# A change to a kernel

A Trainium2 kernel in raw Bass. Each change is traced through the code before it is run; then its result is given, and at the end why.

## The inputs

The reference program's inputs, by name, type and shape:

~~~text
x: float32 [1250, 768]
src: int32 [20000]
dst: int32 [20000]
L0_gnn_W1: float32 [1024, 768]
L0_gnn_att_src1: float32 [8, 128]
L0_gnn_att_dst1: float32 [8, 128]
L0_gnn_b1: float32 [1024]
L0_gnn_W2: float32 [768, 1024]
L0_gnn_att_src2: float32 [1, 768]
L0_gnn_att_dst2: float32 [1, 768]
L0_gnn_b2: float32 [768]
L0_mix_ln1_g: float32 [768]
L0_mix_ln1_b: float32 [768]
L0_mix_qkv_w: float32 [768, 2304]
L0_mix_qkv_b: float32 [2304]
L0_mix_w_orf: float32 [12, 64, 384]
L0_mix_proj_w: float32 [768, 768]
L0_mix_proj_b: float32 [768]
L0_mix_ln2_g: float32 [768]
L0_mix_ln2_b: float32 [768]
L0_mix_fc1_w: float32 [768, 3072]
L0_mix_fc1_b: float32 [3072]
L0_mix_fc2_w: float32 [3072, 768]
L0_mix_fc2_b: float32 [768]
L0_ffn_P: float32 [8, 768, 16]
L0_ffn_C: float32 [8, 64, 16]
L0_ffn_W1: float32 [8, 64, 16, 32]
L0_ffn_b1: float32 [8, 64, 32]
L0_ffn_W2: float32 [8, 64, 32, 16]
L0_ffn_b2: float32 [8, 64, 16]
L0_ffn_G1: float32 [128, 256]
L0_ffn_g1b: float32 [256]
L0_ffn_G2: float32 [256, 768]
L0_ffn_g2b: float32 [768]
L1_gnn_W1: float32 [768, 768]
L1_gnn_a_src1: float32 [8, 96]
L1_gnn_a_dst1: float32 [8, 96]
L1_gnn_b1: float32 [768]
L1_gnn_W2: float32 [768, 768]
L1_gnn_a_src2: float32 [1, 768]
L1_gnn_a_dst2: float32 [1, 768]
L1_gnn_b2: float32 [768]
L1_mix_W_qkv: float32 [768, 2304]
L1_mix_W_proj: float32 [768, 768]
L1_mix_b_proj: float32 [768]
L1_mix_gamma: float32 [768]
L1_mix_beta: float32 [768]
L1_mix_random_features: float32 [256, 64]
L1_ffn_w_in: float32 [512, 768]
L1_ffn_g_in: float32 [768]
L1_ffn_w_out: float32 [768, 256]
L1_ffn_g_out: float32 [256]
~~~

## The kernel

This version passes the check below. Parts that the changes do not touch are left out, as marked.

~~~python
from contextlib import ExitStack, contextmanager
import numpy as np
import concourse.bass as bass
from concourse import mybir
F32 = mybir.dt.float32
BF16 = mybir.dt.bfloat16
F32R = mybir.dt.float32r
F16 = mybir.dt.float16
I32 = mybir.dt.int32
I16 = mybir.dt.int16
ACT = mybir.ActivationFunctionType
ALU = mybir.AluOpType
# ... lines 13 to 15 left out
D = 768
NT = 10
TP = N // NT
KB = D // 128
HEADS = 12
HD = D // HEADS
HP = HEADS // 2
CHUNKS = [(0, 512), (512, 512), (1024, N - 1024)]
# ... lines 24 to 29 left out
ES, ER, EM, EH = 8, 16, 64, 32
EJ = EM * EH // 128
NPART = [(0, 0), (1, 0), (0, 1), (1, 1), (2, 0), (0, 2)]
LOGGED = (1, 3, 5, 7)
PLAIN = tuple(t for t in range(NT) if t not in LOGGED)
EXTRA = 128
RELEASED, RELEASED_AT = {}, []
def new_semaphore(nc, name):
    num = min(nc.free_semaphores, key=lambda n: (RELEASED.get(n, -1), n))
    return nc.alloc_semaphore(name, num=num)
class Stage:
    def __init__(self, nc, name):
        self.nc, self.name, self.sems = nc, name, []
# ... lines 43 to 45 left out
    def sb(self, name, shape, dt=F32):
        return self.ctx.enter_context(self.nc.sbuf_tensor(f"{self.name}_{name}", shape, dt))
    def ps(self, name, shape, dt=F32):
        return self.ctx.enter_context(self.nc.psum_tensor(f"{self.name}_{name}", shape, dt))
    def sem(self, name):
        s = new_semaphore(self.nc, f"{self.name}_{name}")
        self.sems.append(s)
        return s
# ... lines 54 to 60 left out
class Chain:
    def __init__(self, eng, sem, base=0):
        self.eng, self.sem, self.base, self.n = eng, sem, base, 0
    def done(self, ins):
        self.n += 1
        return ins.then_inc(self.sem, 1)
    def wait(self):
        self.eng.wait_ge(self.sem, self.base + self.n)
# ... lines 69 to 71 left out
def tokens(ap2d):
    return ap2d.rearrange("(t p) d -> p t d", p=TP)
def move_rows(eng, to, of, sem):
    eng.dma_start(to[0:ROWS], of[0:ROWS]).then_inc(sem, 16)
    eng.dma_start(to[ROWS:TP], of[ROWS:TP]).then_inc(sem, 16)
# ... lines 77 to 84 left out
    for _ in range(n):
        pe.matmul(bank[:, 0:256].rearrange("p (a n) -> p a n", a=2), ident[:], ident[:].unsqueeze(1).to_broadcast([128, 2, 128]),
                  start=True, stop=True)
class Edges:
    COLS, SLOTS = 8, 2
    def __init__(self, nc, sb, keys_d, adj_flat):
        self.nc, self.keys_d, self.adj_flat = nc, keys_d, adj_flat
        self.chunks = EC // self.COLS
        self.zero = sb("edge_zero", [TP, N // 2])
        self.key = sb("edge_key", [TP, EC])
        self.keys = sb("edge_keys", [TP, self.SLOTS, self.COLS * TP])
        self.weight = sb("edge_weight", [TP, TP], BF16)
        self.spare = sb("edge_spare", [TP, 1])
        self.off, self.val = sb("edge_off", [TP, EC], I32), sb("edge_val", [TP, EC])
        self.cleared = new_semaphore(nc, "edge_cleared")
        self.keys_ld = [new_semaphore(nc, f"edge_keys_ld{u}") for u in range(self.SLOTS)]
        self.cleared_n = 0
# ... lines 102 to 115 left out
    def __init__(self, nc, name, sb):
        self.room = sb(f"{name}_room", [128, NT * D])
        self.x = self.room[0:TP, :].rearrange("p (t d) -> p t d", t=NT)
        self.stored, self.stored_n = new_semaphore(nc, f"{name}_stored"), 32 * (NT // 2)
class EdgeCounts:
    def __init__(self, S, edges):
        self.edges, cols = edges, edges.COLS
        self.keys, self.keys_ld = edges.keys, edges.keys_ld
        self.total = S.sb("total", [TP, 2, cols])
        self.offset = S.sb("offset", [TP, 2, cols])
        self.summed, self.placed, self.ready = S.sem("edge_summed"), S.sem("edge_placed"), S.sem("edge_ready")
        self.added = [S.sem("added0"), S.sem("added1")]
        S.sems.append(edges.cleared)
        S.sems.extend(edges.keys_ld)
    def load(self, sp, k, u):
        sp.wait_ge(self.summed, (k - self.edges.SLOTS + 1) * self.edges.COLS)
        self.edges.load_keys(sp, k, u)
    def count(self, dve, k, u, nth):
        edges, cols = self.edges, self.edges.COLS
        own = bass.ds(k * cols, cols)
# ... lines 136 to 182 left out
        x_ld, gains_ld, low_ld, loaded = [S.sem(f"x_ld{g}") for g in range(pairs)], S.sem("gains_ld"), S.sem("low_ld"), S.sem("loaded")
# ... lines 184 to 333 left out
    def __init__(self, nc, name, sb, w_d):
        self.w, self.w_d = sb(f"{name}_w", [128, 2, KB, 128]), w_d
        self.loaded = new_semaphore(nc, f"{name}_first_ld")
    def load(self, sp):
        for k, c in enumerate((0, D)):
            sp.dma_start(self.w[:, k], kblocks(self.w_d)[:, :, c:c + 128]).then_inc(self.loaded, 16)
def performer_stage(nc, name, ident, y_parts, first, w_d, bias_cols, vbias_d, feat_d, per_head, m, scale, eps, out_d, edges=None, late=None, scan=None):
    mb_n = m // 128
    per = 512 // m
# ... lines 343 to 353 left out
    with Stage(nc, name) as S:
# ... lines 355 to 380 left out
        w_ld, w_high, w_split, o_st = S.sem("w_ld"), S.sem("w_high"), S.sem("w_split"), S.sem("o_st")
# ... lines 382 to 396 left out
        with nc.Block(no_gpsimd_drain=True) as block:
# ... lines 398 to 419 left out
                def store(g):
                    sp.wait_ge(o_kept, g * 4 + 5)
                    move_rows(sp, tokens(out_d)[:, :, bass.ds(g * 128, 128)], o[:], o_st)
# ... lines 423 to 465 left out
                def values(i, split):
                    g = i * 2
                    pe.wait_ge(w_split, split)
                    if not isinstance(i, int):
                        pe.wait_ge(exp_done, g * units + 1)
                    for t in range(NT):
                        if t >= 4 and t % 2 == 0:
                            pe.wait_ge(lo_done, g * 6 + 3 + t // 2 - 1)
                        for kb in range(KB):
                            for n, (yp, wp) in enumerate(passes):
                                ins = pe.matmul(wide[0:TP, phi_banks[t // 2], t % 2 * 256:t % 2 * 256 + 256],
                                                y_parts[yp][:, kb, t * TP:(t + 1) * TP], v_parts[wp][:, :, kb, :],
                                                start=(kb == 0 and n == 0), stop=(kb == KB - 1 and n == 2))
                        if t % 2 == 1:
                            ins.then_inc(v_proj, 1)
# ... lines 481 to 640 left out
            def _(dve):
# ... lines 642 to 658 left out
                def keep_values(i, first_bank=0, end=NT // 2):
                    for b in range(first_bank, end):
                        dve.wait_ge(v_proj, i * 5 + b + 1)
                        got = wide[0:TP, phi_banks[b], :].rearrange("p (t x c) -> p t x c", t=2, x=4)
                        to = v[:, 2 * b:2 * b + 2, :, 0:HD]
# ... lines 664 to 800 left out
class Shifts:
    def __init__(self, S, ident, heads, a_s, a_d, mx, a_s08, a_s02, shift_d, tps):
        self.ident, self.heads, self.shift_d, self.tps = ident, heads, shift_d, tps
        self.cols = a_s, a_d, mx, a_s08, a_s02
        self.m = S.sb("m", [TP, heads, NT])
        self.shift = S.sb("shift", [TP, 2, heads, NT])
        self.rows = S.sb("shift_rows", [heads * NT, 2, TP])
        self.chain, self.ready = S.sem("shift_chain"), S.sem("shift_ready")
        self.turned, self.kept, self.stored = S.sem("shift_turned"), S.sem("shift_kept"), S.sem("shift_stored")
    def make(self, dve):
        a_s, a_d, mx, a_s08, a_s02 = self.cols
        m, shift = self.m, self.shift
        steps_done = Chain(dve, self.chain)
        steps_done.done(dve.tensor_tensor(mx[:], mx[:], a_d[:], ALU.add))
        steps_done.done(dve.tensor_scalar(a_s02[:], a_s[:], 0.2, None, ALU.mult))
        steps_done.done(dve.tensor_scalar(a_s08[:], a_s[:], 0.8, None, ALU.mult))
        steps_done.wait()
        steps_done.done(dve.scalar_tensor_tensor(out=m[:], in0=mx[:], scalar=0.2, in1=mx[:], op0=ALU.mult, op1=ALU.max))
        steps_done.wait()
        dve.tensor_tensor(shift[:, 0], a_d[:], m[:], ALU.subtract).then_inc(self.ready, 1)
        dve.scalar_tensor_tensor(out=shift[:, 1], in0=a_d[:], scalar=0.2, in1=m[:],
                                 op0=ALU.mult, op1=ALU.subtract).then_inc(self.ready, 1)
# ... lines 823 to 827 left out
    def keep(self, dve):
        for r in range(2):
            dve.wait_ge(self.turned, r + 1)
            dve.tensor_copy(self.rows[:, r, :], self.tps(r)[0:self.heads * NT, 0:TP]).then_inc(self.kept, 1)
    def store(self, sp):
        sp.wait_ge(self.kept, 2)
        sp.dma_start(self.shift_d[:, 0:self.heads * N].rearrange("r (a n) -> a r n", n=TP), self.rows[:]).then_inc(self.stored, 16)
class FirstShift:
    def __init__(self, nc, name, sh, shift_d):
        self.sh, self.shift_d = sh, shift_d
        self.loaded = [new_semaphore(nc, f"{name}_first_sh_ld{u}") for u in range(2)]
    def load(self, sp):
# ... lines 840 to 849 stand in the diff
    first_of = {t0: p for p, (t0, _) in enumerate(pieces)}
    half = D // 2
    turns = [("a", 0)]
# ... lines 853 to 857 left out
    with Stage(nc, name) as S:
# ... lines 859 to 875 left out
        split, full_ready = S.sem("split"), S.sem("full_ready")
        xn_ld, x_ld = ([S.sem(f"{s}{p}") for p in range(len(pieces))] for s in ("xn_ld", "x_ld"))
        a_ld = [S.sem(f"a_ld{t}") for t in range(NT)]
        w_ld, bias_ld = [S.sem(f"w_ld{kb}") for kb in range(KB)], S.sem("bias_ld")
        centred = S.sem("centred")
        w_high, w_split, a_high, a_split = (S.sem(s) for s in ("w_high", "w_split", "a_high", "a_split"))
        rows_ld, chain = S.sem("rows_ld"), S.sem("chain")
# ... lines 883 to 889 stand in the diff
        shifts = Shifts(S, ident, *shift_of, lambda r: tps[:, r, KB * 128:KB * 128 + 128]) if shift_of is not None else None
        with nc.Block(no_gpsimd_drain=True) as block:
            @block.sync
            def _(sp):
                def load_tiles(to, src_d, sem, p):
                    tiles = slice(*pieces[p])
                    move_rows(sp, to[:, tiles, :], tokens(src_d)[:, tiles, :], sem[p])
                def load_a(t):
                    move_rows(sp, a[:, t, :], attn_d[t * TP:(t + 1) * TP, :], a_ld[t])
                def load_w(kb):
                    sp.dma_start(w[:, kb, :], w_d[kb * 128:(kb + 1) * 128, :]).then_inc(w_ld[kb], 16)
# ... lines 901 to 916 left out
                if shifts is not None:
                    shifts.store(sp)
                load_tiles(h, xn_d, xn_ld, 1)
                sp.wait_ge(w_split, KB)
                load_tiles(x, x_d, x_ld, 1)
                for t in range(5, NT):
                    load_a(t)
                load_tiles(h, xn_d, xn_ld, 2)
                load_tiles(x, x_d, x_ld, 2)
# ... lines 926 to 933 stand in the diff
                        move_rows(sp, tokens(sum_d)[:, t - 1:t + 1, :], late.tiles[:], late.stored)
# ... lines 935 to 942 stand in the diff
                    n = nth[kind, t]
                    if kind == "y":
                        pe.wait_ge(normed, t + 1)
# ... lines 946 to 959 left out
                for t in range(NT):
# ... lines 961 to 965 left out
                    for kb in range(KB):
                        if t == 0:
                            pe.wait_ge(w_split, kb + 1)
# ... lines 969 to 1029 left out
            def _(dve):
# ... lines 1031 to 1063 left out
                def total(t):
# ... lines 1065 to 1068 left out
                    else:
# ... lines 1070 to 1073 left out
                        to = late.tiles[:, t - NT + 2, :] if late is not None and t >= NT - 2 else x[:, t, :]
# ... lines 1075 to 1103 left out
def fc1_stage(nc, ident, yT, w_d, bias_cols, hidden, mask_d, rows_d, mx, next_cols, next_d, counts_d, logs_d):
# ... lines 1105 to 1109 left out
    with Stage(nc, "fc1") as S:
# ... lines 1111 to 1115 left out
        w_ld = [S.sem("w_ld0"), S.sem("w_ld1")]
        bias_ld, w_high, w_split, done, kept = (S.sem(s) for s in ("bias_ld", "w_high", "w_split", "done", "kept"))
        scan = MaxScan(S, mask_d, rows_d, 8, mx, room)
        next_st = S.sem("next_st")
        counts, log, absent = S.sb("counts", [TP, N], I16), S.sb("log", [TP, N]), S.sb("absent", [TP, N])
        counts_ld, at_least_one, absent_set, logged, log_ready, log_st = (S.sem(s) for s in (
            "counts_ld", "at_least_one", "absent_set", "logged", "log_ready", "log_st"))
        with nc.Block(no_gpsimd_drain=True) as block:
            @block.sync
            def _(sp):
                sp.dma_start(bias[:], bias_cols).then_inc(bias_ld, 16)
                def load(g, u):
                    sp.dma_start(w[:, u], kblocks(w_d)[:, :, bass.ds(g * 128, 128)]).then_inc(w_ld[u], 16)
# ... lines 1129 to 1230 left out
class LateSums:
    SLOTS = 4
    def __init__(self, nc, acc):
        self.acc = acc
        self.stored = [new_semaphore(nc, f"late_sums_st{u}") for u in range(self.SLOTS)]
    def wait(self, sp):
        for u in range(self.SLOTS):
            sp.wait_ge(self.stored[u], 32 * len(range(u, NT, self.SLOTS)))
def fc2_stage(nc, hidden, w_d, bias_d, more_bias_d, sum_d, ahead, ident, shift_of, first, late, expert_parts):
    groups = [(0, 4), (4, 3), (7, 3)]
    kb_n = 4 * KB
    steps = [(g, k) for g in range(len(groups)) for k in range(kb_n)]
    WR, HL, AS = 4, 3, LateSums.SLOTS
    wide, half = 4 * TP, D // 2
    with Stage(nc, "fc2") as S:
# ... lines 1246 to 1251 left out
        w_ld = [S.sem(f"w_ld{u}") for u in range(WR)]
        acc_ld = [S.sem(f"acc_ld{u}") for u in range(AS)]
        bias_ld, bias_ready, based, ahead_ld = (S.sem(s) for s in ("bias_ld", "bias_ready", "based", "ahead_ld"))
        w_high, w_split, x_high, x_split, step_done, o_done, summed = (S.sem(s) for s in (
# ... lines 1256 to 1263 left out
        def wait_step(eng, i):
            g, k = steps[i]
            if k == kb_n - 1:
                eng.wait_ge(o_done, sum(groups[g]))
            else:
                eng.wait_ge(step_done, g * (kb_n - 1) + k + 1)
        with nc.Block(no_gpsimd_drain=True) as block:
            @block.sync
            def _(sp):
                def load_acc(t):
                    if t >= AS:
                        sp.wait_ge(stored[t % AS], 32 * (t // AS))
                    move_rows(sp, acc[:, t % AS, :], sum_d[t * TP:(t + 1) * TP, :], acc_ld[t % AS])
                def store(t):
                    sp.wait_ge(summed, t + 1)
                    move_rows(sp, sum_d[t * TP:(t + 1) * TP, :], acc[:, t % AS, :], stored[t % AS])
                for i, (g, k) in enumerate(steps):
                    if i >= WR:
# ... lines 1282 to 1290 stand in the diff
                        move_rows(sp, more[:], row_bcast(more_bias_d, TP), bias_ld)
                    if i == kb_n + WR:
                        sp.wait_ge(x_split, kb_n)
                    if i >= kb_n + WR and i % 4 == 0 and i // 4 - KB - 1 < len(ahead):
                        move_rows(sp, *ahead[i // 4 - KB - 1], ahead_ld)
                    if i == 42:
                        shifts.store(sp)
# ... lines 1298 to 1300 left out
                    if k == 6 and g:
                        for t in range(sum(groups[g - 1]) - groups[g - 1][1], sum(groups[g - 1])):
                            store(t)
# ... lines 1304 to 1306 left out
                for t in range(groups[-1][0], NT):
                    store(t)
                sp.wait_ge(shifts.stored, 16)
                sp.wait_ge(ahead_ld, 32 * len(ahead))
# ... lines 1311 to 1317 stand in the diff
                for i, (g, k) in enumerate(steps):
                    t0, tn = groups[g]
                    u = i % HL
# ... lines 1321 to 1325 left out
                    pe.wait_ge(w_split, i + 1)
# ... lines 1327 to 1343 left out
            def _(act):
                for i, (g, k) in enumerate(steps):
# ... lines 1346 to 1349 left out
                    act.copy(x_hi[:, u, 0:tn * TP], rows_of(g, k)).then_inc(x_high, 1)
                    act.wait_ge(w_ld[i % WR], 16 * (i // WR + 1))
                    act.copy(w_hi[:, u, :], w[:, i % WR, :]).then_inc(w_high, 1)
# ... lines 1353 to 1389 left out
class Counts:
    SLOTS = 3
    def __init__(self, adj_d, mask_d, counts_d):
        self.adj_d, self.mask_d, self.counts_d = adj_d, mask_d, counts_d
def gat_project_stage(nc, name, ident, x_d, k, act_kind, bias_d, w_d, heads, width, asrc_d, adst_d, h, a_s, a_d, rows_d,
                      ahead=(), h_d=None, ternary=None, edges=None, first=None, ready=None):
    kb_n = k // 128
# ... lines 1397 to 1399 left out
    hh = max(heads // 2, 1)
    with Stage(nc, name) as S:
# ... lines 1402 to 1415 left out
        ahead_ld, h_st = S.sem("ahead_ld"), S.sem("h_st")
# ... lines 1417 to 1419 left out
        if ready is None:
            w_ld = [S.sem(f"w_ld{u}") for u in range(ws)]
        else:
            w_ld = ready[1].loaded
            S.sems.extend(w_ld)
        w_high, w_split, x_high = S.sem("w_high"), S.sem("w_split"), S.sem("x_high")
# ... lines 1426 to 1429 left out
        if edges is not None:
            slots = edges.SLOTS
            adj = S.sb("adj", [TP, slots, 2, N])
            mask = S.sb("mask", [TP, NT, N], BF16)
            counts = S.sb("counts", [TP, N], I16)
# ... lines 1435 to 1743 left out
class Ternary:
    def __init__(self, win_d, wout_d, rounded_d, wmean):
        self.weights = ((win_d, KB, 2 * wout_d.shape[0]), (wout_d, wout_d.shape[0] // 128, D))
        self.rounded_d, self.wmean = rounded_d, wmean
class BitRows:
    def __init__(self, sb, ternary, gin_d):
        self.weights, self.wmean, self.rounded_d = ternary.weights, ternary.wmean, ternary.rounded_d
        self.gin_d = gin_d
        self.quantised = [sb(f"w{k}q", [128, kb_n, cols], BF16) for k, (_, kb_n, cols) in enumerate(self.weights)]
        self.q = sb("q", [TP, NT, D], BF16)
        self.amax = sb("amax", [TP, NT])
class MaxScan:
    def __init__(self, S, mask, rows_d, heads, mx, room=None, slots=2, base=0):
        self.base = base
        self.rows_d, self.heads, self.mx, self.slots = rows_d, heads, mx, slots
        self.mask_d = None if len(mask.shape) == 3 else mask
        if room is not None:
            self.mask, self.row, self.sums = room
        else:
            self.mask = mask if self.mask_d is None else S.sb("mask", [TP, NT, N], BF16)
            self.row = S.sb("row", [TP, slots, N])
            self.sums = S.sb("sums", [TP, 2, N], BF16)
        self.top = S.sb("top", [TP, 2, NT])
        self.mask_ld, self.row_ld = S.sem("mask_ld"), [S.sem("row_ld0"), S.sem("row_ld1")]
        self.top_done, self.scanned, self.paced = S.sem("top_done"), S.sem("scanned"), S.sem("paced")
    def load(self, eng):
        for hd in range(self.heads):
            u = hd % self.slots
            if hd >= self.slots:
                eng.wait_ge(self.top_done, (hd - self.slots + 1) * NT)
            move_rows(eng, self.row[:, u, :], row_bcast(self.rows_d[hd * N:(hd + 1) * N], TP), self.row_ld[u])
            if hd == 0 and self.mask_d is not None:
                move_rows(eng, self.mask[:], tokens(self.mask_d), self.mask_ld)
# ... lines 1777 to 1781 left out
    def tiles(self, dve, hd, u, d0, d1):
        for d in range(d0, d1):
            dve.tensor_tensor_reduce(self.sums[:, d % 2, :], self.mask[:, d, :], self.row[:, u, :], 1.0, NEG,
# ... lines 1785 to 1787 left out
                dve.nop().then_inc(self.paced, 1)
    def finish(self, dve, hd, u):
        dve.tensor_copy(self.mx[:, bass.ds(hd, 1), :], self.top[:, u:u + 1, :]).then_inc(self.scanned, 1)
    def head(self, dve, hd, u, n):
# ... lines 1792 to 1798 stand in the diff
    PR, LEAD = NT // 2, 5
    np_, nl = len(PLAIN), len(LOGGED)
    order = [0, 2, 1, 4, 3, 6, 5, 8, 7, 9]
    pos = {s: k for k, s in enumerate(order)}
    with Stage(nc, name) as S:
        h = S.sb("h", [TP, NT, heads, w])
# ... lines 1805 to 1809 left out
        o = [S.sb("o", [TP, NT, per]), ahead.last]
        ops = S.ps("ops", [128, 2, 4, 512])
        sh_ld, o_st = first.loaded, [S.sem("o_st0"), S.sem("o_st1")]
        S.sems.extend(first.loaded)
        if late is not None:
# ... lines 1815 to 1820 stand in the diff
        def wait_weights(eng, hd, s):
            if s in LOGGED:
                eng.wait_ge(p_logged, hd * nl + nl + LOGGED.index(s) + 1)
            else:
                eng.wait_ge(p_done, hd * np_ + np_ + PLAIN.index(s) + 1)
        with nc.Block(no_gpsimd_drain=True) as block:
            @block.sync
            def _(sp):
                for u in range(2):
                    sp.nop().then_inc(o_st[u], 32)
                def load(hd, u):
                    for r in range(2):
# ... lines 1833 to 1855 stand in the diff
                    sp.wait_ge(late.stored, 32)
                for u in range(2):
                    sp.wait_ge(o_st[u], 32 * (heads // 2) + 32 - 32 * u)
            @block.gpsimd
            def _(pool):
                def mask(hd):
                    for n, s in enumerate(LOGGED):
                        pool.wait_ge(u_done, hd * NT + s + 1)
                        for r0, r1 in ((0, ROWS), (ROWS, TP)):
                            pool.dma_start(e[r0:r1, s, :], logs_d[n, r0:r1, :], accum_op=ALU.add).then_inc(masked[n], 16)
# ... lines 1866 to 1868 left out
            def _(act):
                def keep_out(hd, u, t):
                    b = t // 3
                    if t == 0:
                        act.wait_ge(rden_ready, hd + 1)
                        act.wait_ge(o_st[u], (hd - u) * 16 + 32)
                    act.activation(o[u][:, t, :], ops[0:TP, u, b, t % 3 * w:t % 3 * w + per], ACT.Copy,
                                   scale=rden[:, t:t + 1]).then_inc(o_kept, 1)
                def body(hd, last=None):
                    for k, s in enumerate(order):
                        if s in LOGGED:
                            act.wait_ge(masked[LOGGED.index(s)], hd * 32 + 32)
                            act.wait_ge(p_used, hd * NT + pos[s] + PR + 1)
                            act.activation(p[:, pos[s] % PR, :], e[:, s, :], ACT.Exp,
                                           bias=a_s02[:, bass.ds(hd, 1), s]).then_inc(p_logged, 1)
                        else:
                            act.wait_ge(u_done, hd * NT + s + 1)
                            act.activation(e[:, s, :], e[:, s, :], ACT.Exp,
                                           bias=a_s02[:, bass.ds(hd, 1), s]).then_inc(e_done, 1)
# ... lines 1888 to 1900 left out
            def _(dve):
# ... lines 1902 to 1924 left out
                def weights(hd, u, last=None, more=True):
                    for s in range(NT):
                        if s == 3 and last is not None:
                            scales(*last)
                        if isinstance(hd, int) and hd == 0:
                            for n in begin[s]:
                                ahead_of(hd, u, n, more)
                        else:
                            ahead_of(hd, u, s + LEAD, more)
# ... lines 1934 to 1939 stand in the diff
                with dve.Fori(0, heads // 2 - 1) as i:
                    for u in range(2):
                        weights(i * 2 + u + 1, 1 - u, (i * 2 + u, u))
                weights(heads - 1, 1, (heads - 2, 0), more=False)
                scales(heads - 1, 1)
            @block.tensor
            def _(pe):
# ... lines 1947 to 1961 left out
                pe.wait_ge(o_kept, heads * NT + NT)
                keep_warm(pe, ops[:, 0, 0, :], ident, 6)
class OneHeadIn:
    def __init__(self, nc, name, k, width, bias_d, w_d, asrc_d, adst_d):
        self.nc, self.name, self.kb_n, self.ctx, self.w_ctx = nc, name, k // 128, ExitStack(), ExitStack()
        self.last, self.stored_n = self.sb(self.ctx, "last", [TP, NT, width]), k - width
        self.bias, self.att = self.sb(self.ctx, "bias", [TP, k]), self.sb(self.ctx, "att", [TP, 2, D])
        self.w = self.sb(self.w_ctx, "w", [128, self.kb_n, D])
        self.from_d = bias_d, w_d, asrc_d, adst_d
        self.w_ld, self.rows_ld = new_semaphore(nc, f"{name}_w_ld"), new_semaphore(nc, f"{name}_rows_ld")
    def sb(self, ctx, s, shape, dt=F32):
        return ctx.enter_context(self.nc.sbuf_tensor(f"{self.name}_{s}", shape, dt, side="right"))
# ... lines 1974 to 1983 stand in the diff
class FirstCounts:
    def __init__(self, nc, name, tiles, counts_d):
        self.tiles, self.counts_d, self.loaded = tiles, counts_d, new_semaphore(nc, f"{name}_first_counts_ld")
    def load(self, sp):
        move_rows(sp, self.tiles[:], tokens(self.counts_d)[:, 0:2, :], self.loaded)
def one_head_project_stage(nc, name, ident, x_d, k, act_kind, own, mask_d, first, h_hi, h_lo, a_s08, a_s02, sh):
    kb_n = k // 128
# ... lines 1991 to 1993 left out
    with Stage(nc, name) as S:
        w, w_hi, w_lo = own.w, S.sb("w_hi", [128, kb_n, D], F32R), own.low_parts(S.ctx)
        bias, att = own.bias, own.att
        S.sems += [own.w_ld, own.rows_ld]
# ... lines 1998 to 2016 left out
        w_high, w_split, x_high = S.sem("w_high"), S.sem("w_split"), S.sem("x_high")
# ... lines 2018 to 2241 left out
def one_head_attend_stage(nc, name, ident, counts_d, first, h_hi, h_lo, a_s08, a_s02, sh, base_d, x, mv, eps=None, xT=None, bit=None, more=None):
# ... lines 2243 to 2249 left out
    with Stage(nc, name) as S:
        later = S.sb("counts", [TP, NT - 2, N], I16)
# ... lines 2252 to 2264 left out
            shift, ascale = S.sb("shift", [TP, NT]), S.sb("ascale", [TP, NT])
# ... lines 2266 to 2293 left out
        with nc.Block(no_gpsimd_drain=True) as block:
# ... lines 2295 to 2419 left out
            def _(dve):
# ... lines 2421 to 2483 left out
                for i in range(END if bit is not None else count + 2):
# ... lines 2485 to 2498 left out
                    if 0 <= i - 2 < count:
# ... lines 2500 to 2502 left out
                        dve.tensor_tensor(lo[:, j % PR, 0:wd], e[:, j % US, 0:wd], hi[:, j % PR, 0:wd].bitcast(F32),
                                          ALU.subtract).then_inc(lo_done, 1)
# ... lines 2505 to 2529 left out
class RouterIn:
    def __init__(self, nc, p_d):
        self.p_d, self.loaded = p_d, new_semaphore(nc, "router_p_ld")
    def place(self, sb):
        self.pw = sb("router_pw", [128, KB, 128])
    def load(self, sp):
        sp.dma_start(self.pw[:], kblocks(self.p_d)).then_inc(self.loaded, 16)
class ProjectWeights:
    def __init__(self, nc, name, sb, w_d):
        self.w, self.w_d = sb(f"{name}_w", [128, KB, w_d.shape[1]]), w_d
        self.loaded = [new_semaphore(nc, f"{name}_w_ld{kb}") for kb in range(KB)]
    def load(self, sp):
        for kb in range(KB):
            sp.dma_start(self.w[:, kb, :], self.w_d[kb * 128:(kb + 1) * 128, :]).then_inc(self.loaded[kb], 16)
class ExpertParts:
    def __init__(self, w1_d, parts_d):
        self.w1_d, self.parts_d = w1_d, parts_d
    def place(self, S):
        self.w1, self.pieces = S.sb("e_w1", [128, EM * EH]), S.sb("e_w1p", [128, 3, EM * EH], BF16)
# ... lines 2549 to 2568 stand in the diff
        self.z, self.w1 = sb("z", [128, 2, N], BF16), sb("w1", [128, 2, EM * EH], BF16)
        self.w2, self.b2 = sb("w2", [128, 2, EJ + 1, ER]), sb("b2", [EM, 2, 32])
        self.b1 = sb("b1", [128, ES, EJ])
        self.from_d = z_parts_d, w1_parts_d, b1_d, w2_d, b2_d
    def load_parts(self, sp, s, u, sem):
        z_parts_d, w1_parts_d, _, _, _ = self.from_d
        rows = slice(s * ER, (s + 1) * ER)
# ... lines 2576 to 2578 left out
    def load_bias(self, sp, sem):
        of = self.from_d[2].rearrange("s (m hh j) -> hh m s j", hh=2, j=EJ)
        for hh in range(2):
            sp.dma_start(self.b1[hh * EM:(hh + 1) * EM], of[hh]).then_inc(sem, 16)
    def load_second(self, sp, s, u, sem):
        w2_d, b2_d = self.from_d[3:]
        of = w2_d[s].rearrange("(mi hh jt) j r -> hh mi j jt r", mi=4, hh=2)
        for hh in range(2):
            for mi in range(4):
                sp.dma_start(self.w2[hh * EM + mi:(hh + 1) * EM:4, u, 0:EJ, :], of[hh, mi]).then_inc(sem, 16)
        sp.dma_start(self.b2[:, u, 0:ER], b2_d[s]).then_inc(sem, 16)
def router_stage(nc, ident, xT, ahead, c_d, z_parts_d, wT, doubled, g2_cols, g2_d, first):
    sm = ES * EM
    with Stage(nc, "router") as S:
        pw = ahead.pw
        S.sems.append(ahead.loaded)
        cb = S.sb("cb", [128, sm])
        zT, zr = S.sb("zT", [128, N]), S.sb("zr", [128, N])
        zp = S.sb("zp", [128, 3, N], BF16)
        raw, less, e = (S.sb(s, [TP, 2, ES, EM]) for s in ("raw", "less", "e"))
# ... lines 2599 to 2603 left out
        zps = S.ps("zps", [128, 3, 512])
        wps = S.ps("wps", [128, 2, 512])
        c_ld = S.sem("c_ld")
        z_done, z_kept, s_done, s_kept = (S.sem(s) for s in ("z_done", "z_kept", "s_done", "s_kept"))
# ... lines 2608 to 2614 stand in the diff
            return ((t + 1) * TP - 1) // 512
        with nc.Block(no_gpsimd_drain=True) as block:
            @block.sync
            def _(sp):
# ... lines 2619 to 2627 left out
                sp.wait_ge(z_split, 3)
                sp.dma_start(z_parts_d.rearrange("k p n -> p k n"), zp[:]).then_inc(parts_st, 16)
# ... lines 2630 to 2632 left out
                for t0, t1 in ((0, 4), (4, 8), (8, NT)):
                    cols = slice(t0 * TP, t1 * TP)
                    sp.wait_ge(w_kept, 2 * t1)
                    for two in range(2):
                        here, there = slice(two * EM, (two + 1) * EM), slice((1 - two) * EM, (2 - two) * EM)
                        sp.dma_start(wT[there, two:ES:2, cols], wT[here, two:ES:2, cols]).then_inc(doubled, 16)
                sp.wait_ge(g2_st, 16)
                sp.wait_ge(parts_ld, 16 * 2 * 2 * len(NPART))
# ... lines 2641 to 2654 stand in the diff
                    c0, cn = CHUNKS[c]
                    for kb in range(KB):
                        ins = pe.matmul(zps[:, c, 0:cn], pw[:, kb, :], xT[:, kb, c0:c0 + cn],
                                        start=(kb == 0), stop=(kb == KB - 1))
                    ins.then_inc(z_done, 1)
                def scores(t):
                    pe.wait_ge(z_kept, chunk_of(t) + 1)
                    if t >= 2:
                        pe.wait_ge(s_kept, t - 1)
                    pe.matmul(sps[0:TP, t % 2, :], zT[:, t * TP:(t + 1) * TP], cb[:], start=True, stop=True).then_inc(s_done, 1)
                pe.wait_ge(ahead.loaded, 16)
# ... lines 2666 to 2684 left out
            def _(act):
                def keep_scores(t):
# ... lines 2687 to 2690 left out
                    act.copy(raw[:, t % 2].rearrange("p s m -> p (s m)"), sps[0:TP, t % 2, :]).then_inc(s_kept, 1)
# ... lines 2692 to 2695 left out
                def keep_weights(t):
                    cols = slice(t * TP, (t + 1) * TP)
                    got = wps[:, t % 2, :].rearrange("p (b n) -> p b n", b=4)[:, :, 0:TP]
                    act.wait_ge(turned, t + 1)
                    for two in range(2):
                        here = slice(two * EM, (two + 1) * EM)
                        act.copy(wT[here, two:ES:2, cols], got[here]).then_inc(w_kept, 1)
                def keep_latent(c):
# ... lines 2704 to 2709 stand in the diff
                exps(0)
                keep_latent(1)
                keep_latent(2)
                for t in range(NT):
                    if t and t + 1 < NT:
                        keep_scores(t + 1)
                    if t:
# ... lines 2717 to 2722 stand in the diff
                dve.memset(cb[:], 0.0).then_inc(cb_zero, 1)
                dve.memset(first.b2[:, :, ER:32], 0.0).then_inc(cleared, 1)
                dve.memset(first.w2[:, :, EJ, :], 0.0).then_inc(cleared, 1)
                def best_of(t):
# ... lines 2727 to 2731 left out
                def take(t):
# ... lines 2733 to 2737 left out
                    dve.tensor_tensor(e[:, u], raw[:, u], best, ALU.subtract).then_inc(diff, 1)
# ... lines 2739 to 2772 left out
def expert_stage(nc, first, wT, doubled, combT, comb_stored, g2_d, x, mix_weights):
# ... lines 2774 to 2778 left out
    with Stage(nc, "expert") as S:
# ... lines 2780 to 2789 left out
        with nc.Block(no_gpsimd_drain=True) as block:
# ... lines 2791 to 2811 left out
            def _(pe):
# ... lines 2813 to 2822 left out
                def sums(q):
# ... lines 2824 to 2867 left out
class MixWeights:
    def __init__(self, nc, w1_d, b1_cols, w2_d):
        self.from_d = w1_d, b1_cols, w2_d
        self.loaded = new_semaphore(nc, "mix_w_ld")
    def place(self, sb):
        self.w1, self.b1, self.w2 = sb("mix_w1", [128, 2, 128]), sb("mix_b1", [128, 2]), sb("mix_w2", [128, 2, D])
    def load(self, sp):
        w1_d, b1_cols, w2_d = self.from_d
        sp.dma_start(self.b1[:], b1_cols).then_inc(self.loaded, 16)
        sp.dma_start(self.w1[:], w1_d.rearrange("p (g n) -> p g n", g=2)).then_inc(self.loaded, 16)
        sp.dma_start(self.w2[:], kblocks(w2_d)).then_inc(self.loaded, 16)
# ... lines 2879 to 2903 left out
        def piece(q):
            return tps[:, q % 2, 0:KB // 2 * 128].rearrange("p (kb n) -> p kb n", kb=KB // 2)[:, :, 0:TP]
# ... lines 2906 to 3026 left out
        loaded = S.sem("loaded")
# ... lines 3028 to 3210 left out
def gat_one_head(nc, name, ident, x_d, k, act_kind, own, counts_d, mask_d, base_d, x_of, mv_of,
                 eps=None, xT_of=None, bit_of=None, more=None):
    with ExitStack() as ctx:
        h_hi, h_lo = (ctx.enter_context(nc.sbuf_tensor(f"{name}_{s}", [TP, NT, D + 2], F32R)) for s in ("h_hi", "h_lo"))
        sh = ctx.enter_context(nc.sbuf_tensor(f"{name}_sh", [TP, 2, N], F32))
        a_s08, a_s02 = (ctx.enter_context(nc.sbuf_tensor(f"{name}_{s}", [TP, NT], F32)) for s in ("a_s08", "a_s02"))
        first = FirstCounts(nc, name, ctx.enter_context(nc.sbuf_tensor(f"{name}_counts01", [TP, 2, N], I16)), counts_d)
# ... lines 3218 to 3226 left out
def gps_two_layers(nc, inp, out_d):
# ... lines 3228 to 3231 left out
    xn_d, attn_d, sum_d, x2_d = (dram(s, [N, D]) for s in ("xn_d", "attn_d", "sum_d", "x2_d"))
    counts_d = dram("counts_d", [N, N], I16)
    h0_d, h1_d = dram("h0_d", [N, 8 * 129]), dram("h1_d", [N, 8 * 97])
# ... lines 3235 to 3238 left out
    logs_d = dram("logs_d", [len(LOGGED), TP, N])
    g1a_d, g1b_d = dram("g1a_d", [N, 7 * 128]), dram("g1b_d", [N, 7 * 96])
    rows_d, shift_d = dram("rows_d", [8 * N]), dram("shift_d", [2, 8 * N])
# ... lines 3242 to 3245 left out
    def sb(ctx, name, shape, dt=F32, side="left"):
        return ctx.enter_context(nc.sbuf_tensor(name, shape, dt, side=side))
    def high_low(ctx, name, side="left"):
        return sb(ctx, f"{name}_hi", [128, KB, N], F32R, side), sb(ctx, f"{name}_lo", [128, KB, N], F32R, side)
    with ExitStack() as top:
        ident = sb(top, "ident", [128, 128])
# ... lines 3252 to 3254 left out
        with ExitStack() as ctx:
            edges = Edges(nc, lambda s, shape, dt=F32: sb(ctx, s, shape, dt), keys_d, adj_flat)
            late = LateRows(nc, "xn", lambda s, shape: sb(ctx, s, shape))
# ... lines 3258 to 3267 left out
        with ExitStack() as graph:
            with ExitStack() as mlp:
# ... lines 3270 to 3277 left out
                first_shift = FirstShift(nc, "gat00att", rows[:, 0:4 * N].rearrange("p (u r n) -> p u r n", u=2, r=2), shift_d)
                counts = rows[:, 4 * N:4 * N + NT * N // 2].bitcast(I16).rearrange("p (t n) -> p t n", t=NT)
                a_s08, a_s02 = (rows[:, c0:c0 + 8 * NT].rearrange("p (h t) -> p h t", h=8) for c0 in (9 * N, 9 * N + 8 * NT))
                sums = LateSums(nc, sb(mlp, "late_sums", [TP, LateSums.SLOTS, D], side="right"))
# ... lines 3282 to 3285 left out
            own = OneHeadIn(nc, "gat01proj", 1024, 128, inp["L0_gnn_b1"], inp["L0_gnn_W2"],
                            inp["L0_gnn_att_src2"], inp["L0_gnn_att_dst2"])
            gat_attend_stage(nc, "gat00att", ident, counts, 8, 128, a_s08, a_s02, shift_d, g1a_d, h0_d, own, logs_d, first_shift, sums=sums)
        with ExitStack() as layer:
            between = layer.enter_context(ExitStack())
            with ExitStack() as ffn:
# ... lines 3292 to 3298 left out
                with ExitStack() as ctx:
# ... lines 3300 to 3306 left out
                    doubled = new_semaphore(nc, "router_doubled")
                    router_stage(nc, ident, xT, router_in, inp["L0_ffn_C"], z_parts_d, wT, doubled, inp["L0_ffn_g2b"], g2_d, first)
                    combT, comb_stored = xT[:, 0, :], new_semaphore(nc, "comb_stored")
# ... lines 3310 to 3313 left out
                mix_stage(nc, ident, combT, comb_stored, mix_weights, x1, 1e-5, x2_d, xn_d, parts, project_weights)
            gat_project_stage(nc, "gat10proj", ident, xn_d, D, None, None, inp["L1_gnn_W1"], 8, 96,
                              inp["L1_gnn_a_src1"], inp["L1_gnn_a_dst1"], None, a_s, a_d, rows_d, h_d=h1_d, ternary=ternary, first=first,
                              ready=(parts, project_weights))
            between.close()
            performer_stage(nc, "perf1", ident, parts, first, inp["L1_mix_W_qkv"], None, None, inp["L1_mix_random_features"], False, 256,
                            1.0, 1e-6, attn_d, scan=(mask_d, rows_d, 8, mx))
# ... lines 3321 to 3334 stand in the diff
                                      lambda: sb(ctx, "mv3", [TP, NT, 2], side="right"),
                                      bit_of=lambda: BitRows(lambda s, shape, dt=F32: sb(ctx, f"bitrows_{s}", shape, dt, side="right"),
                                                             ternary, inp["L1_ffn_g_in"]))
            bitlinear_stage(nc, ident, x3, bit, inp["L1_ffn_g_out"], out_d)
# ... lines 3339 to 3381 left out
~~~

## The check

Each version is built for the chip and then run in the instruction-level simulator with its race detector on. The run must end, and the outputs must be finite and agree with the reference within bounds. A version can fail by a data race, a semaphore race, a deadlock, NaN or inf, wrong values, a read of memory that it has not written, or a refusal by the build. The simulator fills memory that was never written with NaN and refuses most reads of bytes that still belong to an earlier tile. The race detector takes semaphore waits and drains, with what follows from them, as order. Queue order serves between TensorE's matmuls and transposes, except in the row-tile case below; on another engine it does not order a compute instruction's write after an earlier compute instruction's read, whatever the distance. It also counts as data races, when nothing orders them, two engines on one PSUM bank and 32-partition quadrant, reads included; two matmuls from different row tiles of one tiling mode into one bank and quadrant; and two Pool instructions in which different Q7 cores both read or both write the same 16 partitions, the cores being counted from each operand's start partition. A wait on an engine's compute instruction covers its earlier compute instructions. Most reads of SBUF or PSUM bytes last written under another tensor's name are refused, padding included.

## Change 1, to the kernel above

~~~diff
--- before.py
+++ after.py
@@ -840,10 +840,17 @@
         for u in range(2):
             for r in range(2):
                 move_rows(sp, self.sh[:, u, r, :], row_bcast(self.shift_d[r, u * N:(u + 1) * N], TP), self.loaded[u])
+class PlainCounts:
+    def __init__(self, nc, name, tiles, counts_d):
+        self.tiles, self.counts_d = tiles, counts_d
+        self.loaded = {s: new_semaphore(nc, f"{name}_counts_ld{s}") for s in PLAIN}
+    def load(self, sp):
+        for s in PLAIN:
+            move_rows(sp, self.tiles[:, s, :], tokens(self.counts_d)[:, s, :], self.loaded[s])
 class LateStore:
     def __init__(self, nc, name, tiles):
         self.tiles, self.stored = tiles, new_semaphore(nc, f"{name}_late_st")
-def proj_stage(nc, name, ident, attn_d, w_d, bias_d, xn_d, x_d, sum_d, eps, gain, shift, yT, ahead=(), more_shift_d=None,
+def proj_stage(nc, name, ident, attn_d, w_d, bias_d, xn_d, x_d, sum_d, eps, gain, shift, yT, counts=None, more_shift_d=None,
                shift_of=None, first=None, late=None):
     turn = yT is not None
     pieces = [(0, 2), (2, 5), (5, NT)]
@@ -883,7 +890,6 @@
         turned, kept, y_kept, h_done, h_read, var_ready, std_ready = (S.sem(s) for s in (
             "turned", "kept", "y_kept", "h_done", "h_read", "var_ready", "std_ready"))
         normed, sum_ready, stored = S.sem("normed"), S.sem("sum_ready"), S.sem("stored")
-        ahead_ld = S.sem("ahead_ld")
         def turned_a(t):
             n = nth["a", t]
             return tps[:, n % 2, 0:KB * 128].rearrange("p (kb n) -> p kb n", kb=KB)[:, :, 0:TP]
@@ -926,8 +932,8 @@
                 if first is not None:
                     sp.wait_ge(shifts.stored, 16)
                     first.load(sp)
-                for to, src_d in ahead:
-                    move_rows(sp, to, src_d, ahead_ld)
+                if counts is not None:
+                    counts.load(sp)
                 for t in range(1, NT, 2):
                     sp.wait_ge(sum_ready, t + 1)
                     if late is not None and t == NT - 1:
@@ -935,8 +941,6 @@
                     else:
                         move_rows(sp, tokens(sum_d)[:, t - 1:t + 1, :], x[:, t - 1:t + 1, :], stored)
                 sp.wait_ge(stored, 32 * NT // 2 - (32 if late is not None else 0))
-                if ahead:
-                    sp.wait_ge(ahead_ld, 32 * len(ahead))
             @block.tensor
             def _(pe):
                 def turn_tile(kind, t):
@@ -1282,9 +1286,9 @@
                         sp.wait_ge(w_split, i - WR + 1)
                     sp.dma_start(w[:, i % WR, :], w_d[k * 128:(k + 1) * 128, :]).then_inc(w_ld[i % WR], 16)
                     t0, tn = groups[g]
-                    if i == 20:
+                    if i == 4:
                         expert_parts.load(sp)
-                    if i == 50:
+                    if i == 56:
                         expert_parts.store(sp)
                     if i == 10:
                         move_rows(sp, bias[:], row_bcast(bias_d, TP), bias_ld)
@@ -1311,7 +1315,7 @@
                 sp.wait_ge(expert_parts.stored, 16)
             @block.gpsimd
             def _(pool):
-                expert_parts.make(pool)
+                expert_parts.make(pool, lambda eng, n: eng.wait_ge(w_split, 6 + 2 * n))
             @block.tensor
             def _(pe):
                 keep_warm(pe, ops[:, 3, :], ident, 9)
@@ -1792,7 +1796,7 @@
         self.start(dve, hd, u, n)
         self.tiles(dve, hd, u, 0, NT)
         self.finish(dve, hd, u)
-def gat_attend_stage(nc, name, ident, adj, heads, width, a_s08, a_s02, shift_d, out_d, h_d, ahead, logs_d, first, late=None, sums=None):
+def gat_attend_stage(nc, name, ident, adj, heads, width, a_s08, a_s02, shift_d, out_d, h_d, ahead, logs_d, first, late=None, sums=None, counts=None):
     per = width
     w = per + 1
     banks = [(0, 3), (3, 3), (6, 3), (9, 1)]
@@ -1815,6 +1819,8 @@
             S.sems.append(late.stored)
         if sums is not None:
             S.sems.extend(sums.stored)
+        if counts is not None:
+            S.sems.extend(counts.loaded.values())
         u_done, e_done, p_done, p_used = (S.sem(s) for s in ("u_done", "e_done", "p_done", "p_used"))
         chain, rden_ready, o_kept = (S.sem(s) for s in ("chain", "rden_ready", "o_kept"))
         p_logged, masked = S.sem("p_logged"), [S.sem(f"masked{n}") for n in range(nl)]
@@ -1833,23 +1839,22 @@
                         move_rows(sp, sh[:, u, r, :], row_bcast(shift_d[r, bass.ds(hd * N, N)], TP), sh_ld[u])
                 def store(hd, u):
                     sp.wait_ge(o_kept, hd * NT + 3 * NT)
-                    move_rows(sp, tokens(out_d)[:, :, bass.ds(hd * per, per)], o[u][:], o_st[u])
+                    move_rows(sp, tokens(out_d)[:, :, hd * per:(hd + 1) * per], o[u][:], o_st[u])
                 for t in range(NT):
                     move_rows(sp, h[:, t].rearrange("p h w -> p (h w)"), h_d[t * TP:(t + 1) * TP, :], h_ld[t])
                 if sums is not None:
                     sums.wait(sp)
-                ahead.load(sp)
-                def next_rows(hd, u):
+                def next_rows(hd):
                     sp.wait_ge(u_done, (hd - 1) * NT)
-                    load(hd, u)
-                next_rows(2, 0)
-                next_rows(3, 1)
+                    load(hd, hd % 2)
+                next_rows(2)
+                next_rows(3)
                 store(0, 0)
-                with sp.Fori(1, heads // 2 - 1) as i:
-                    next_rows(i * 2 + 2, 0)
-                    store(i * 2 - 1, 1)
-                    next_rows(i * 2 + 3, 1)
-                    store(i * 2, 0)
+                for hd in range(4, heads):
+                    next_rows(hd)
+                    ahead.load_weights(sp, (2 * hd - 8, 2 * hd - 7))
+                    store(hd - 3, (hd - 3) % 2)
+                ahead.load_rows(sp)
                 store(heads - 3, 1)
                 store(heads - 2, 0)
                 if late is not None:
@@ -1934,6 +1939,8 @@
                         if s not in LOGGED:
                             dve.wait_ge(e_done, hd * np_ + PLAIN.index(s) + 1)
                             dve.wait_ge(p_used, hd * NT + pos[s] + PR + 1)
+                            if counts is not None and isinstance(hd, int) and hd == 0:
+                                dve.wait_ge(counts.loaded[s], 32)
                             dve.scalar_tensor_tensor(out=p[:, pos[s] % PR, :], in0=e[:, s, :], scalar=1.0, in1=adj[:, s, :],
                                                      op0=ALU.min, op1=ALU.mult).then_inc(p_done, 1)
                 weights(0, 0)
@@ -1974,10 +1981,12 @@
     def low_parts(self, ctx):
         self.w_ctx.close()
         return self.sb(ctx, "w_lo", [128, self.kb_n, D], F32R)
-    def load(self, sp):
-        bias_d, w_d, asrc_d, adst_d = self.from_d
-        for kb in range(self.kb_n):
-            sp.dma_start(self.w[:, kb, :], w_d[kb * 128:(kb + 1) * 128, :]).then_inc(self.w_ld, 16)
+    def load_weights(self, sp, blocks):
+        for kb in blocks:
+            if kb < self.kb_n:
+                sp.dma_start(self.w[:, kb, :], self.from_d[1][kb * 128:(kb + 1) * 128, :]).then_inc(self.w_ld, 16)
+    def load_rows(self, sp):
+        bias_d, _, asrc_d, adst_d = self.from_d
         move_rows(sp, self.bias[:], row_bcast(bias_d, TP), self.rows_ld)
         move_rows(sp, self.att[:, 0, :], row_bcast(asrc_d, TP), self.rows_ld)
         move_rows(sp, self.att[:, 1, :], row_bcast(adst_d, TP), self.rows_ld)
@@ -2549,20 +2558,28 @@
         self.w1_ld, self.split, self.less, self.stored = (S.sem(s) for s in ("e_w1_ld", "e_w1_split", "e_w1_less", "e_w1_st"))
     def load(self, sp):
         sp.dma_start(self.w1[:], self.w1_d.rearrange("s r n -> (s r) n")).then_inc(self.w1_ld, 16)
-    def make(self, pool):
+    PIECES = 4
+    def make(self, pool, pace):
         tiles = self.w1[:].rearrange("p (m hh j) -> p j hh m", hh=2, j=EJ)
-        def piece(k):
-            return self.pieces[:, k, :].rearrange("p (j hh m) -> p j hh m", hh=2, j=EJ)
+        step, done = EJ // self.PIECES, 0
         pool.wait_ge(self.w1_ld, 16)
         for k in range(3):
-            if k:
-                pool.wait_ge(self.less, k)
-            pool.tensor_copy(piece(k), tiles).then_inc(self.split, 1)
-            if k < 2:
-                pool.wait_ge(self.split, k + 1)
-                pool.tensor_tensor(tiles, tiles, piece(k), ALU.subtract).then_inc(self.less, 1)
+            to = self.pieces[:, k, :].rearrange("p (j hh m) -> p j hh m", hh=2, j=EJ)
+            for n in range(self.PIECES):
+                js = slice(n * step, (n + 1) * step)
+                pace(pool, done)
+                done += 1
+                if k:
+                    pool.wait_ge(self.less, (k - 1) * self.PIECES + n + 1)
+                pool.tensor_copy(to[:, js], tiles[:, js]).then_inc(self.split, 1)
+            for n in range(self.PIECES if k < 2 else 0):
+                js = slice(n * step, (n + 1) * step)
+                pace(pool, done)
+                done += 1
+                pool.wait_ge(self.split, k * self.PIECES + n + 1)
+                pool.tensor_tensor(tiles[:, js], tiles[:, js], to[:, js], ALU.subtract).then_inc(self.less, 1)
     def store(self, sp):
-        sp.wait_ge(self.split, 3)
+        sp.wait_ge(self.split, 3 * self.PIECES)
         sp.dma_start(self.parts_d.rearrange("k p n -> p k n"), self.pieces[:]).then_inc(self.stored, 16)
 class ExpertIn:
     def __init__(self, sb, z_parts_d, w1_parts_d, b1_d, w2_d, b2_d):
@@ -2608,7 +2625,7 @@
         best_ready, taken, diff, exp_done, chosen, summed, scaled, weighed = (S.sem(s) for s in (
             "best_ready", "taken", "diff", "exp_done", "chosen", "summed", "scaled", "weighed"))
         turned, w_kept = S.sem("turned"), S.sem("w_kept")
-        z_split, pchain = S.sem("z_split"), S.sem("pchain")
+        z_split, z_less = S.sem("z_split"), S.sem("z_less")
         parts_st, g2_st, parts_ld, w_ld = (S.sem(s) for s in ("parts_st", "g2_st", "parts_ld", "w_ld"))
         cb_zero, cleared = S.sem("cb_zero"), S.sem("cleared")
         def chunk_of(t):
@@ -2641,14 +2658,10 @@
                 sp.wait_ge(w_ld, 16 * (2 + 2 * 9))
             @block.gpsimd
             def _(pool):
-                steps_done = Chain(pool, pchain)
                 pool.wait_ge(z_kept, 3)
-                for k in range(3):
-                    nc.gpsimd.tensor_copy(zp[:, k, :], zT[:] if k == 0 else zr[:]).then_inc(z_split, 1)
+                for k in range(2):
                     pool.wait_ge(z_split, k + 1)
-                    if k < 2:
-                        steps_done.done(nc.gpsimd.tensor_tensor(zr[:], zT[:] if k == 0 else zr[:], zp[:, k, :], ALU.subtract))
-                        steps_done.wait()
+                    nc.gpsimd.tensor_tensor(zr[:], zT[:] if k == 0 else zr[:], zp[:, k, :], ALU.subtract).then_inc(z_less, 1)
             @block.tensor
             def _(pe):
                 def latent(c):
@@ -2704,6 +2717,12 @@
                     c0, cn = CHUNKS[c]
                     act.wait_ge(z_done, c + 1)
                     act.copy(zT[:, c0:c0 + cn], zps[:, c, 0:cn]).then_inc(z_kept, 1)
+                def split_latent(k):
+                    if k:
+                        act.wait_ge(z_less, k)
+                    else:
+                        act.wait_ge(z_kept, len(CHUNKS))
+                    act.copy(zp[:, k, :], zT[:] if k == 0 else zr[:]).then_inc(z_split, 1)
                 keep_latent(0)
                 keep_scores(0)
                 keep_scores(1)
@@ -2717,6 +2736,8 @@
                         exps(t)
                     if t:
                         keep_weights(t - 1)
+                    if t in (1, 3, 5):
+                        split_latent(t // 2)
                 keep_weights(NT - 1)
             @block.vector
             def _(dve):
@@ -3321,14 +3342,15 @@
         with ExitStack() as graph:
             counts = sb(graph, "counts1", [TP, NT, N], I16)
             a_s08, a_s02 = (sb(graph, f"{s}_1", [TP, 8, NT]) for s in ("a_s08", "a_s02"))
+            plain_counts = PlainCounts(nc, "gat10att", counts, counts_d)
             late = LateStore(nc, "proj1", sb(graph, "late1", [TP, 2, D]))
             first_shift = FirstShift(nc, "gat10att", sb(graph, "sh1", [TP, 2, 2, N]), shift_d)
             proj_stage(nc, "proj1", ident, attn_d, inp["L1_mix_W_proj"], inp["L1_mix_b_proj"], xn_d, x2_d, sum_d,
-                       1e-5, inp["L1_mix_gamma"], inp["L1_mix_beta"], None, ahead=[(counts[:], tokens(counts_d))], more_shift_d=inp["L1_gnn_b2"],
+                       1e-5, inp["L1_mix_gamma"], inp["L1_mix_beta"], None, counts=plain_counts, more_shift_d=inp["L1_gnn_b2"],
                        shift_of=(8, a_s, a_d, mx, a_s08, a_s02, shift_d), first=first_shift, late=late)
             own = OneHeadIn(nc, "gat11proj", D, 96, inp["L1_gnn_b1"], inp["L1_gnn_W2"],
                             inp["L1_gnn_a_src2"], inp["L1_gnn_a_dst2"])
-            gat_attend_stage(nc, "gat10att", ident, counts, 8, 96, a_s08, a_s02, shift_d, g1b_d, h1_d, own, logs_d, first_shift, late)
+            gat_attend_stage(nc, "gat10att", ident, counts, 8, 96, a_s08, a_s02, shift_d, g1b_d, h1_d, own, logs_d, first_shift, late, counts=plain_counts)
         with ExitStack() as ctx:
             x3, _, bit = gat_one_head(nc, "gat11", ident, g1b_d, D, "elu", own, counts_d, mask_d, sum_d,
                                       lambda: sb(ctx, "x3", [TP, NT, D], side="right"),
~~~

### Trace

1. Hunks in order.
- `PlainCounts`: six semaphores, one per tile in PLAIN; loads only tiles 0, 2, 4, 6, 8, 9 of `counts1`.
- `proj_stage`: `ahead` becomes `counts`; `ahead_ld` and its closing wait go; `counts.load(sp)` comes in.
- `fc2_stage`: `expert_parts.load` moves from i=20 to i=4, `store` from 50 to 56; `make` gets a pace on `w_split`.
- `gat_attend_stage`: `counts` argument, its semaphores added to `S.sems`; the sp `Fori` unrolled; `ahead.load` split into weight pairs and rows; dve waits `counts.loaded[s]`.
- `OneHeadIn`: `load_weights`, `load_rows`.
- `ExpertParts.make`: four slices per pass; `store` waits 12.
- Router: `pchain` replaced by `z_less`; the three `zp` copies move from Pool to ACT.
- Top level: `plain_counts` built and handed to both stages.

2. Counts load. Each tile gets one `move_rows`, two DMAs of 16, so `loaded[s]` ends at 32. The reader is `scalar_tensor_tensor(... in1=adj[:, s, :])` behind `dve.wait_ge(counts.loaded[s], 32)`. For `weights(0, 0)`, hd is the int 0, so all six tiles are waited for. Each semaphore serves one tile, and 32 is the full sum of its two DMAs, so no partial completion can meet the wait. Later heads, in the Fori or at heads-1, run on the same dve after those waits. The order therefore holds for them.

3. Are tiles 1, 3, 5, 7 read without a write? The printed read of `adj` sits under `if s not in LOGGED`. LOGGED tiles are masked by the Pool accumulate from `logs_d`, and ACT's Exp writes `p` directly from `e`. No printed line reads `adj` for a logged tile. Lines 1902 to 1924, which hold `ahead_of`, are left out. The one-head stage takes `counts_d` rather than this tensor. No unwritten read is visible.

4. The proj block can now end while the count DMAs are still flying. Is their destination freed? `counts` belongs to `graph`, which spans the attend stage, so the bytes stay reserved. `first.load(sp)` leaves its own DMAs in the same manner, with waits in the next stage. The semaphores are created outside the proj stage and enter `S.sems` only in attend, so proj's exit does not release them. By attend's exit all six have been waited to 32. For gat00 `counts=None`, and both new branches are skipped.

5. sp order in attend, heads=8. Old: rows 2, 3, store 0; i=1: rows 4, store 1, rows 5, store 2; i=2: rows 6, store 3, rows 7, store 4; then stores 5 and 6. New loop, hd=4: `next_rows(4)` waits `u_done` 30 and loads slot 0, then `store(1, 1)`, which waits `o_kept` 40. hd=5: slot 1, `store(2, 0)`. hd=7: `u_done` 60, slot 1, `store(4, 0)`. The sequence of waits is identical. The inserted weight loads carry no wait, so no new cycle arises. `hd * per:(hd + 1) * per` names the same columns as the `bass.ds` form.

6. Weight blocks: hd 4, 5, 6, 7 give (0,1), (2,3), (4,5), (6,7). With k=1024, `kb_n`=8 and all eight load. With D=768, `kb_n`=6 and hd=7's pair is skipped by `if kb < self.kb_n`. `w_ld` ends at 16·kb_n as before, in the same block order. `rows_ld` still receives six DMAs. Could `own.w` overlap bytes that `late_sums` stores still read? `sums.wait(sp)` stands before every load, now as before.

7. fc2 pace. `done` runs over k=0: 4 copies and 4 subtractions, k=1: 8 more, k=2: 4, so 0..19; thresholds 6..44. `w_split` reaches 72 steps (PE waits i+1 for i up to 71). sp blocks at i=56 on `split` 12; Pool's last wait of 44 needs step 43, whose weight DMA sp issued at i=43. Each load's own wait is `w_split` i-3, and Pool's needs are all issued ahead of the store. The load at i=4 precedes Pool's `w1_ld` wait without depending on Pool. No cycle. The final `expert_parts.stored` wait remains. `e_w1` is its own tensor of this stage, so the earlier load touches no fc2 buffer.

8. Slice ordering in `make`. EJ = 64·32/128 = 16, step 4, slices 0:4, 4:8, 8:12, 12:16, covering all of j. k=0, n=0: the copy gives `split` 1; the subtraction waits `split` 0+0+1=1 and writes the js the copy read. While it runs, copies n=1..3 may still be reading. Is that an overlap? `tiles` puts j innermost in `(m hh j)`, so subtraction 0 touches elements 0..3 of each 16 and the others 4..15: disjoint bytes, though interleaved. k=1, n=0 copy waits `less` 1, n=3 waits 4; subtraction n waits `split` 4+n+1, covering the copy's read (WAR) and its `to` write (RAW). k=2, n=3 waits `less` 4+3+1=8. `split` totals 12, matching the store.

9. Pool cores: every operand starts at partition 0 and spans 128, so each core keeps its own 16 partitions. The Trainium skill's GPSIMD page warns that consecutive Pool instructions are no barrier between Q7 cores; here the dependences carry semaphore waits as well. Operands are in SBUF. The slice adds no dim beyond j, hh, m.

10. Router chain. ACT t=1: `split_latent(0)` waits `z_kept` 3, met by its own `keep_latent` calls 0..2 before the loop; it writes `zp[0]`, `z_split` 1. Pool waits `z_kept` 3 and `z_split` 1, writes `zr`, `z_less` 1. ACT t=3 waits `z_less` 1, reads `zr`, writes `zp[1]`, `z_split` 2. Pool waits 2 before overwriting `zr`, so ACT's read is finished and its own earlier write has been observed through ACT; `z_less` 2. ACT t=5 waits 2, writes `zp[2]`, `z_split` 3. The t//2 values are 0, 1, 2.

11. Can the later `z_split` 3 close a cycle through sp? sp waits there, then stores the parts and issues the doubled copies. ACT up to t=5 needs `turned`, `s_done` and dve results. The printed waits of PE and ACT name nothing sp produces after that point: `doubled` is taken on by the expert stage and the g2 and parts loads are drained at sp's end. Some ACT and dve lines are left out. Values: the copy rounds the fp32 source to BF16, and Pool subtracts exactly the stored bytes, so the three-part split keeps its meaning. The Trainium skill puts ScalarE's internal compute at FP32 and treats a plain copy as one of its operations, so both operands are legal.

12. Removed names: `pchain` and `steps_done` served only the replaced Pool lines as printed; `ahead_ld` in proj loses its increments, its wait and its creation together. Six more semaphores live from proj1 to gat10att are small against the 256 on the core, of which some are reserved, though the total cannot be formed. SBUF does not grow.

13. Weighing: no fault appears in the printed lines. The riskiest new access is the in-place interleaved subtraction on `tiles[:, js]`, closed by `pool.wait_ge(self.split, k * self.PIECES + n + 1)` and disjoint j ranges; the next is dve's read of `counts1`, closed by `dve.wait_ge(counts.loaded[s], 32)`. The forecast is a pass, with residual doubt in the omitted lines.

Verdict before the run: it passes the check (chance of passing: 88 in 100).

### Result

The version passed the check. It also gave the right result on a Trainium2 chip.

## Why change 1 passed

A near version failed with a data race:

~~~text
RaceCondition: Single-core race (core 0)
READ(router_zT) without proper synchronization with prior op WRITE(router_zT) which is Activation instruction #1193, but this READ is only synchronized with Activation instructions through #1192.
Prior Instruction I-15145 : ACT TensorCopy wait:S[router_z_done]>=2 out=[dt.float32@router_zT_set+512:[[1250, 128], [1, 512]]] in=[dt.float32@router_zps_set+512:[[1536, 128], [1, 512]]]  update:S[router_z_kept]++1
Current Instruction I-15158 : ACT TensorCopy out=[dt.bfloat16@router_zp_set:[[3750, 128], [1, 1250]]] in=[dt.float32@router_zT_set:[[1250, 128], [1, 1250]]]  update:S[router_z_split]++1
~~~

From that version to this one:

~~~diff
--- before.py
+++ after.py
@@ -2721,4 +2721,6 @@
                     if k:
                         act.wait_ge(z_less, k)
+                    else:
+                        act.wait_ge(z_kept, len(CHUNKS))
                     act.copy(zp[:, k, :], zT[:] if k == 0 else zr[:]).then_inc(z_split, 1)
                 keep_latent(0)
~~~

The place where it could most easily have broken is the move of the three `zp` copies from Pool to ACT. `split_latent(0)` reads all 1250 columns of `zT`, which ACT itself wrote in three chunks through `keep_latent`. On Pool the old code had `pool.wait_ge(z_kept, 3)` in front of that read. On ACT the read follows its writers in the same queue, but the checker takes semaphore waits and drains as order, not queue order on ACT. The line that keeps it right is `act.wait_ge(z_kept, len(CHUNKS))`: `CHUNKS` has three entries and each `keep_latent` adds 1, so the wait covers every chunk.

The near version lacks exactly that `else` branch. Its message names the pair: I-15145 writes `router_zT_set+512`, 512 columns, the second chunk, and I-15158 reads `router_zT` over 1250 columns into `zp`, synchronized only through Activation instruction #1192 while the writer is #1193.

The rule comes from the message. The skill's VectorE page measures a stale same-engine read on ScalarE too, for an accumulator output used as the next operation's `scale`; whether this copy pair, which stands further apart, would go stale on a chip is not run. For k = 1 and 2, `z_less` orders the reads of `zr`.

The trace in hindsight. The forecast was right. Step 10 decided it: it names `z_kept` 3 ahead of `split_latent(0)` and follows `z_less` and `z_split` through all three passes. It treats that wait as a liveness matter, "met by its own `keep_latent` calls", and does not say that it is what orders ACT's read after ACT's own writes; step 13 leaves this place out of the riskiest accesses. The counts hold on recount: 32 per counts semaphore, 20 paces with thresholds 6 to 44, `split` 12, `less` 8. Steps 3, 11 and 12 rested partly on left-out lines; the pass settles those doubts for the simulator, and the right result on the chip agrees.

To carry over. When a copy moves to the engine that wrote its source, check that a wait on the producer's semaphore moves with it, since on ACT the race detector does not take queue order as ordering a read after that engine's own earlier write.
